# Moving part of the dense layer's window statistics from the vector engine to the scalar engine

A Trainium2 kernel in raw Bass, reviewed for correctness before it was run.

## The reference

~~~python
import numpy as np
import jax
import jax.numpy as jnp
def _softmax(x, axis=-1):
    return jax.nn.softmax(x, axis=axis)
def _gelu(x):
    return jax.nn.gelu(x, approximate=True)
def _silu(x):
    return jax.nn.silu(x)
def _sigmoid(x):
    return jax.nn.sigmoid(x)
def _layernorm(x, axis=-1, eps=1e-5):
    m = jnp.mean(x, axis=axis, keepdims=True)
    v = jnp.var(x, axis=axis, keepdims=True)
    return (x - m) / jnp.sqrt(v + eps)
def _scatter_add(tgt, idx, src, axis=0):
    return tgt.at[idx].add(src)
def _segment_sum(src, seg, n):
    return jax.ops.segment_sum(src, seg, n)
kernel_name = 'mk_conv_preact_d4_conv_nchw32_7b67e4'
def setup_inputs(seed: int = 0):
    np.random.seed(seed)
    _w = jnp.asarray
    def _rec_inputs():
        import jax
        import jax.numpy as jnp
        _gk = jax.random.key(seed)
        x = -0.0001329 + 0.9999 * jax.random.normal(jax.random.fold_in(_gk, 1), (8, 32, 384, 384), jnp.float32)
        return x
    x = _rec_inputs()
    def _L0_conv_setup():
        import jax, jax.numpy as jnp
        import numpy as np
        from jax import lax
        B, C, H, W = (16, 32, 384, 384)
        NK = 32
        K = 3
        HID = 128
        key = jax.random.key(seed)
        ks = jax.random.split(key, 5)
        x = jax.random.normal(ks[0], (B, C, H, W), dtype=jnp.float32)
        w1 = jax.random.normal(ks[1], (C, HID), dtype=jnp.float32) * (1.0 / np.sqrt(C))
        b1 = jnp.zeros((HID,), dtype=jnp.float32)
        w2 = jax.random.normal(ks[2], (HID, NK * K * K), dtype=jnp.float32) * (1.0 / np.sqrt(HID))
        b2 = jnp.zeros((NK * K * K,), dtype=jnp.float32)
        return {'x': x, 'w1': w1, 'b1': b1, 'w2': w2, 'b2': b2}
    _L0_conv_all = _L0_conv_setup()
    _L0_conv_in = {k: v for k, v in _L0_conv_all.items() if k in ('w1', 'b1', 'w2', 'b2', )}
    del _L0_conv_all
    def _L1_conv_setup():
        import jax, jax.numpy as jnp
        import numpy as np
        from jax import lax
        def ste_sign(t):
            return t + lax.stop_gradient(jnp.sign(t) - t)
        key = jax.random.key(seed)
        kx, kw = jax.random.split(key)
        x = jax.random.normal(kx, (8, 32, 384, 384), dtype=jnp.float32)
        W = jax.random.normal(kw, (32, 32, 3, 3), dtype=jnp.float32)
        return {'x': x, 'W': W}
    _L1_conv_all = _L1_conv_setup()
    _L1_conv_in = {k: v for k, v in _L1_conv_all.items() if k in ('W', )}
    del _L1_conv_all
    def _L2_conv_setup():
        import jax, jax.numpy as jnp
        import numpy as np
        from jax import lax
        B, C, H, W = (16, 32, 384, 384)
        NK = 32
        K = 3
        HID = 128
        key = jax.random.key(seed)
        ks = jax.random.split(key, 5)
        x = jax.random.normal(ks[0], (B, C, H, W), dtype=jnp.float32)
        w1 = jax.random.normal(ks[1], (C, HID), dtype=jnp.float32) * (1.0 / np.sqrt(C))
        b1 = jnp.zeros((HID,), dtype=jnp.float32)
        w2 = jax.random.normal(ks[2], (HID, NK * K * K), dtype=jnp.float32) * (1.0 / np.sqrt(HID))
        b2 = jnp.zeros((NK * K * K,), dtype=jnp.float32)
        return {'x': x, 'w1': w1, 'b1': b1, 'w2': w2, 'b2': b2}
    _L2_conv_all = _L2_conv_setup()
    _L2_conv_in = {k: v for k, v in _L2_conv_all.items() if k in ('w1', 'b1', 'w2', 'b2', )}
    del _L2_conv_all
    def _L3_conv_setup():
        import jax, jax.numpy as jnp
        import numpy as np
        from jax import lax
        B, C, H, W = (16, 32, 384, 384)
        NK = 32
        K = 3
        HID = 128
        key = jax.random.key(seed)
        ks = jax.random.split(key, 5)
        x = jax.random.normal(ks[0], (B, C, H, W), dtype=jnp.float32)
        w1 = jax.random.normal(ks[1], (C, HID), dtype=jnp.float32) * (1.0 / np.sqrt(C))
        b1 = jnp.zeros((HID,), dtype=jnp.float32)
        w2 = jax.random.normal(ks[2], (HID, NK * K * K), dtype=jnp.float32) * (1.0 / np.sqrt(HID))
        b2 = jnp.zeros((NK * K * K,), dtype=jnp.float32)
        return {'x': x, 'w1': w1, 'b1': b1, 'w2': w2, 'b2': b2}
    _L3_conv_all = _L3_conv_setup()
    _L3_conv_in = {k: v for k, v in _L3_conv_all.items() if k in ('w1', 'b1', 'w2', 'b2', )}
    del _L3_conv_all
    return {
        "x": x,
        "L0_conv_w1": _L0_conv_in["w1"],
        "L0_conv_b1": _L0_conv_in["b1"],
        "L0_conv_w2": _L0_conv_in["w2"],
        "L0_conv_b2": _L0_conv_in["b2"],
        "L1_conv_W": _L1_conv_in["W"],
        "L2_conv_w1": _L2_conv_in["w1"],
        "L2_conv_b1": _L2_conv_in["b1"],
        "L2_conv_w2": _L2_conv_in["w2"],
        "L2_conv_b2": _L2_conv_in["b2"],
        "L3_conv_w1": _L3_conv_in["w1"],
        "L3_conv_b1": _L3_conv_in["b1"],
        "L3_conv_w2": _L3_conv_in["w2"],
        "L3_conv_b2": _L3_conv_in["b2"],
    }
def reference(x, L0_conv_w1, L0_conv_b1, L0_conv_w2, L0_conv_b2, L1_conv_W, L2_conv_w1, L2_conv_b1, L2_conv_w2, L2_conv_b2, L3_conv_w1, L3_conv_b1, L3_conv_w2, L3_conv_b2):
    import jax
    import jax.numpy as jnp
    def _L0_conv_ref(x, w1, b1, w2, b2):
        import jax, jax.numpy as jnp
        import numpy as np
        from jax import lax
        B, C, H, W = (16, 32, 384, 384)
        NK = 32
        K = 3
        HID = 128
        b, c, h, w = x.shape
        pooled = x.mean(axis=(2, 3))
        hdn = jax.nn.relu(pooled @ w1 + b1)
        kernels = (hdn @ w2 + b2).reshape(b, NK, K, K)
        xg = x[:, :NK].reshape(1, b * NK, h, w)
        wgt = kernels.reshape(b * NK, 1, K, K)
        pad = K // 2
        out = lax.conv_general_dilated(xg, wgt, window_strides=(1, 1), padding=[(pad, pad), (pad, pad)], feature_group_count=b * NK, dimension_numbers=('NCHW', 'OIHW', 'NCHW'))
        return out.reshape(b, NK, h, w)
    def _L1_conv_ref(x, W):
        import jax, jax.numpy as jnp
        import numpy as np
        from jax import lax
        def ste_sign(t):
            return t + lax.stop_gradient(jnp.sign(t) - t)
        xb = ste_sign(x)
        wb = ste_sign(W)
        out = lax.conv_general_dilated(xb, wb, window_strides=(1, 1), padding=[(1, 1), (1, 1)], dimension_numbers=('NCHW', 'OIHW', 'NCHW'))
        return out
    def _L2_conv_ref(x, w1, b1, w2, b2):
        import jax, jax.numpy as jnp
        import numpy as np
        from jax import lax
        B, C, H, W = (16, 32, 384, 384)
        NK = 32
        K = 3
        HID = 128
        b, c, h, w = x.shape
        pooled = x.mean(axis=(2, 3))
        hdn = jax.nn.relu(pooled @ w1 + b1)
        kernels = (hdn @ w2 + b2).reshape(b, NK, K, K)
        xg = x[:, :NK].reshape(1, b * NK, h, w)
        wgt = kernels.reshape(b * NK, 1, K, K)
        pad = K // 2
        out = lax.conv_general_dilated(xg, wgt, window_strides=(1, 1), padding=[(pad, pad), (pad, pad)], feature_group_count=b * NK, dimension_numbers=('NCHW', 'OIHW', 'NCHW'))
        return out.reshape(b, NK, h, w)
    def _L3_conv_ref(x, w1, b1, w2, b2):
        import jax, jax.numpy as jnp
        import numpy as np
        from jax import lax
        B, C, H, W = (16, 32, 384, 384)
        NK = 32
        K = 3
        HID = 128
        b, c, h, w = x.shape
        pooled = x.mean(axis=(2, 3))
        hdn = jax.nn.relu(pooled @ w1 + b1)
        kernels = (hdn @ w2 + b2).reshape(b, NK, K, K)
        xg = x[:, :NK].reshape(1, b * NK, h, w)
        wgt = kernels.reshape(b * NK, 1, K, K)
        pad = K // 2
        out = lax.conv_general_dilated(xg, wgt, window_strides=(1, 1), padding=[(pad, pad), (pad, pad)], feature_group_count=b * NK, dimension_numbers=('NCHW', 'OIHW', 'NCHW'))
        return out.reshape(b, NK, h, w)
    def _gn(v, G=16, eps=1e-5):
        B_, C_, H_, W_ = v.shape
        g = v.reshape(B_, G, C_ // G, H_, W_)
        m = jnp.mean(g, axis=(2, 3, 4), keepdims=True)
        s = jnp.var(g, axis=(2, 3, 4), keepdims=True)
        return ((g - m) / jnp.sqrt(s + eps)).reshape(v.shape)
    def _ln_c(v, eps=1e-6):
        m = jnp.mean(v, axis=1, keepdims=True)
        s = jnp.var(v, axis=1, keepdims=True)
        return (v - m) / jnp.sqrt(s + eps)
    def _ln_t(v, eps=1e-5):
        m = jnp.mean(v, axis=-1, keepdims=True)
        s = jnp.var(v, axis=-1, keepdims=True)
        return (v - m) / jnp.sqrt(s + eps)
    def _to_tokens(v):
        B_, C_, H_, W_ = v.shape
        return v.reshape(B_, C_, H_ * W_).transpose(0, 2, 1)
    def _from_tokens(t, like):
        B_, C_, H_, W_ = like.shape
        return t.transpose(0, 2, 1).reshape(B_, C_, H_, W_)
    x = x + _L0_conv_ref(_gn(x), L0_conv_w1, L0_conv_b1, L0_conv_w2, L0_conv_b2)
    x = x + _L1_conv_ref(_gn(x), L1_conv_W)
    x = x + _L2_conv_ref(_gn(x), L2_conv_w1, L2_conv_b1, L2_conv_w2, L2_conv_b2)
    x = x + _L3_conv_ref(_gn(x), L3_conv_w1, L3_conv_b1, L3_conv_w2, L3_conv_b2)
    return x
_drawn_inputs = setup_inputs
def setup_inputs(seed=0):
    import zlib
    import numpy as np
    out = dict(_drawn_inputs(seed))
    spreads = {'L0_conv_b1': (0.0, 0.1),
     'L0_conv_b2': (0.0, 0.1),
     'L2_conv_b1': (0.0, 0.736),
     'L2_conv_b2': (0.0, 0.497),
     'L3_conv_b1': (0.0, 0.712),
     'L3_conv_b2': (0.0, 0.469)}
    factors = {'L2_conv_w1': 64.0, 'L2_conv_w2': 4.727, 'L3_conv_w1': 64.0, 'L3_conv_w2': 4.706}
    for name, (base, spread) in spreads.items():
        noise = np.random.default_rng([zlib.crc32(name.encode()), seed]).standard_normal(out[name].shape)
        drawn = base * np.exp(spread * noise) if base else spread * noise
        out[name] = jnp.asarray(drawn.astype(out[name].dtype))
    for name, factor in factors.items():
        out[name] = (out[name] * factor).astype(out[name].dtype)
    return out
~~~

## The kernel before

This version passed the check below.

Parts that the change does not touch are left out, as marked.

~~~python
from contextlib import ExitStack
import numpy as np
import concourse.bass as bass
from concourse import mybir
from concourse.alu_op_type import AluOpType as ALU
ACT = mybir.ActivationFunctionType
AX = mybir.AxisListType
F32 = mybir.dt.float32
F16 = mybir.dt.float16
BF16 = mybir.dt.bfloat16
F8 = mybir.dt.float8e4
U8 = mybir.dt.uint8
B, C, H, W = 8, 32, 384, 384
HID = 128
TAPS = 9
S = 16
R = 8
CH = 1
P = S * CH * R
HV = C // CH
G = H // R
WS = W // S
N = G * WS
THIRDS = 3
KN = N // THIRDS
LAYERS = 4
DENSE = 1
DEPTHWISE = [0, 2, 3]
ND = len(DEPTHWISE)
GN_EPS = 1e-5
PAIRS = C // 2
STEP_MEANS, STEP_VAR, STEP_TAPS = PAIRS - 4, PAIRS - 3, PAIRS - 2
AHEAD_FIRST = 8
AHEAD_ACT = [(AHEAD_FIRST + i, i % 2) for i in range(PAIRS)]
AHEAD_WITH = [2, 6, 9, 13]
AHEAD_DVE = [(AHEAD_FIRST + PAIRS + n, 2) for n in range(len(AHEAD_WITH))]
AHEAD_LATE = [(AHEAD_FIRST + PAIRS + len(AHEAD_WITH) + n, (0, 2, 1)[n % 3]) for n in range(4)]
AHEAD = AHEAD_ACT + AHEAD_DVE + AHEAD_LATE
AHEAD_SLOTS = 3
LATE_WITH = [0, 1, 2, 4]
ARRIVE_WITH = [7, 8, 10, 11]
DVE_AHEAD = C - len(AHEAD_ACT)
LOAD_WITH = [g + (3 if 2 * g < AHEAD_FIRST else 7) for g in range(PAIRS)]
BATCH_PAIRS = 2
BATCHES = PAIRS // BATCH_PAIRS
BATCH_CH = 2 * BATCH_PAIRS
HALO_SLOTS = 3
W_CHUNKS = 2
TOP, BOTTOM, LEFT, RIGHT, CORNERS, ONES_ROW = 0, 16, 32, 40, 48, 52
HALF = P // 2
SP_COPIES = 8
POOL_COPIES = 8
SUBS = 32
WINDOWS = 6
WROWS = G // WINDOWS
WN = WROWS * WS
PITCH = WS + 1
PLANE = (WROWS + 2) * PITCH
STAGED = (G + 2) * PITCH
GROUPS = 4
D_SLOTS = 3
D_HALVES = 2
D_CH = C // D_HALVES
D_LAST = WINDOWS * D_HALVES - 1
D_BY_DVE = [D_LAST - 4, D_LAST - 2]
D_BY_POOL = [n for n in range(D_LAST) if n not in D_BY_DVE]
A_HALO = 0
A_W = A_HALO + HALO_SLOTS * BATCH_PAIRS * N * 4
A_STAGE = A_W + W_CHUNKS * (BATCH_CH + BATCH_PAIRS) * P * 4
A_END = A_STAGE + 2 * (BATCH_CH * STAGED + 4)
SIGN_BYTES = SUBS * PLANE + 64
A_SIGN = 0
A_DSTAGE = A_SIGN + 2 * SIGN_BYTES
A_D = A_DSTAGE + SUBS * WN * 2
A_DENSE_END = A_D + D_SLOTS * D_CH * WN * 2
ARENA = max(A_END, A_DENSE_END)
STAGE_BYTES = BATCH_CH * STAGED + 4
C_ONES = 0
C_SEL = C_ONES + P
C_OUTSIDE = C_SEL + ND * P
C_INSIDE = C_OUTSIDE + 4
C_DENSE = C_INSIDE + 4
C_MASKS = C_DENSE + 16 * TAPS
C_KEPT = C_DENSE
M_TY, M_TX = 3 * R, 3 * 4
M_BAND = 2 * (M_TY + M_TX) + 1
MASKS = M_BAND + 2 * P
C_ALL = C_MASKS + MASKS
def places():
    p = np.arange(P)
    center = [(q % R, q // R) for q in p]
    halo = {}
# ... lines 93 to 102 left out
def shape_constants():
# ... lines 104 to 140 left out
    for q in range(P):
        a, b = q // 64, q // 32 % 2
        for a_out in range(2):
            for b_out in range(2):
                for kind in range(4):
                    di = (1 if a_out else -1) if kind in (1, 3) else 0
                    dj = (1 if b_out else -1) if kind in (2, 3) else 0
                    dy, dx = 2 * di + a - a_out, 2 * dj + b - b_out
                    if abs(dy) <= 1 and abs(dx) <= 1:
# ... lines 150 to 152 left out
def act_channels(s, li):
    if li == 0:
        return [c for c in range(C) if c % BATCH_CH < 2] if s == 0 else [c for c, _ in AHEAD_ACT]
    return []
def dve_channels(s, li):
    if li == 0:
        return [c for c in range(C) if c % BATCH_CH >= 2] if s == 0 else []
    return list(range(C))
def stat_count(channels, s, li):
    return sum(len(channels(t, m)) for t in range(s + 1) for m in range(ND) if (t, m) <= (s, li))
def evictor(d, g, k):
    return "dve" if d % ND == 0 and k != 1 else "act"
def conv_preact_kernel(nc, x, w1, b1, w2, b2, w_dense, consts, out):
    ctx = ExitStack()
    with ctx:
        def sb(name, shape, dt):
            return ctx.enter_context(nc.sbuf_tensor(name, shape, dt))
        def sem(name):
            return ctx.enter_context(nc.semaphore(name))
# ... lines 172 to 190 left out
        newton = sb("newton", [P, C], F32)
        pooled = sb("pooled", [P, C], F32)
        fill = sb("fill", [P, 2, 4, PAIRS], F32)
        hid_sum = sb("hid_sum", [HID, 1], F32)
        hidden = sb("hidden", [HID, P], F32)
        halo_taps = sb("halo_taps", [P, PAIRS, TAPS], F32)
        tap_sum = sb("tap_sum", [P, PAIRS], F32)
        dense_stats = sb("dense_stats", [P, C, WINDOWS, 6], F32)
        sums = sb("sums", [P, PAIRS, THIRDS], F32)
        neg_parts = sb("neg_parts", [P, THIRDS], F32)
        neg_mean = sb("neg_mean", [P, PAIRS], F32)
        acc = ctx.enter_context(nc.psum_tensor("acc", [P, 8, 512], F32))
        signs = nc.dram_tensor("signs", [P, C, STAGED // 2], F16, kind="Internal").ap()
        dense_out = nc.dram_tensor("dense_out", [WINDOWS, P, C, WN], F16, kind="Internal").ap()
        def part(start, size, dt):
            return arena[:, start // 4:(start + size) // 4].bitcast(dt)
        halo = arena[:, A_HALO // 4:A_W // 4].rearrange("p (k q n) -> p k q n", k=HALO_SLOTS, q=BATCH_PAIRS)
        w_all = arena[:, A_W // 4:A_STAGE // 4]
        w_center = w_all[:, 0:W_CHUNKS * BATCH_CH * P].rearrange("p (k c m) -> p k c m", k=W_CHUNKS, c=BATCH_CH)
        w_halo = w_all[:, W_CHUNKS * BATCH_CH * P:].rearrange("p (k q m) -> p k q m", k=W_CHUNKS, q=BATCH_PAIRS)
        ahead = [part(A_STAGE + k * N * 4, N * 4, F32) for k in range(2)] + [dense_stats[:].rearrange("p c w s -> p (c w s)")]
        stage_bytes = part(A_STAGE, 2 * STAGE_BYTES, F8)
        stage = [stage_bytes[:, k * STAGE_BYTES:k * STAGE_BYTES + BATCH_CH * STAGED]
                 .rearrange("p (c g w) -> p c g w", c=BATCH_CH, w=PITCH) for k in range(2)]
        sign_in = [part(A_SIGN + k * SIGN_BYTES, SIGN_BYTES, F8) for k in range(2)]
        sign_pairs = [part(A_SIGN + k * SIGN_BYTES, SIGN_BYTES, F16) for k in range(2)]
        d_stage = part(A_DSTAGE, SUBS * WN * 2, F16).rearrange("p (u n) -> p u n", u=SUBS)
        d_in = part(A_D, D_SLOTS * D_CH * WN * 2, F16).rearrange("p (k c n) -> p k c n", k=D_SLOTS, c=D_CH)
        raw = dense_stats[:].rearrange("p c w s -> p (c w s)")[:, 0:C * TAPS]
        raw_masks = arena[:, A_STAGE // 4:A_STAGE // 4 + MASKS]
        dense_taps = arena[:, A_END // 4:A_END // 4 + 16 * TAPS]
        ones = cst[:, C_ONES:C_ONES + P]
        ps_gmean = acc[:, 6, 0:C]
        ps_half = acc[:, 6, C:2 * C]
        ps_var = acc[:, 6, 2 * C:3 * C]
        ps_sign = acc[:, 6, 3 * C:3 * C + PAIRS * THIRDS].rearrange("p (g k) -> p g k", k=THIRDS)
        ps_taps = acc[:, 7, 0:C * TAPS]
        spread_c = acc[:, 7, C * TAPS:C * TAPS + BATCH_CH * 4 * R].rearrange("p (c x i) -> p c x i", x=4, i=R)
        spread_h = acc[:, 7, C * TAPS + BATCH_CH * 4 * R:C * TAPS + (BATCH_CH + BATCH_PAIRS) * 4 * R]\
            .rearrange("p (q x i) -> p q x i", x=4, i=R)
        taps = acc[:, 6, 3 * C + PAIRS * THIRDS:3 * C + PAIRS * THIRDS + C * TAPS].rearrange("p (c t) -> p c t", t=TAPS)
        turned_c = turned_all[:, 0:12 * C].rearrange("p (c y x) -> p c y x", y=3, x=4)
        turned_h = turned_all[:, 12 * C:].rearrange("p (c y x) -> p c y x", y=3, x=4)
        spare = arena[:, A_END // 4 + 16 * TAPS:]
        channel_parts = spare[:, 0:(THIRDS + 1) * 6].rearrange("p (k s) -> p k s", s=6)
        pair_stats = spare[:, (THIRDS + 1) * 6:][:, 0:4 * THIRDS * 6].rearrange("p (t e k s) -> p t e k s", t=2, e=2, k=THIRDS)
        params_in = sem("params_in")
        dense_in = sem("dense_in")
        cleared = sem("cleared")
        masks_ready = sem("masks_ready")
        setup_done = sem("setup_done")
        loaded = [sem(f"loaded{g}") for g in range(PAIRS)]
        stored = [sem(f"stored{g}") for g in range(PAIRS)]
        ahead_in = [sem(f"ahead_in{k}") for k in range(AHEAD_SLOTS)]
        act_stat = sem("act_stat")
# ... lines 246 to 251 left out
        var_ready = sem("var_ready")
        std_ready = sem("std_ready")
        fill_ready = sem("fill_ready")
        hidden_ready = sem("hidden_ready")
        taps_ready = sem("taps_ready")
        center_ready = sem("center_ready")
        halo_w_ready = sem("halo_w_ready")
        acc_full = [sem(f"acc_full{k}") for k in range(THIRDS)]
        acc_free = [sem(f"acc_free{k}") for k in range(THIRDS)]
        halo_sides = [sem(f"halo_sides{k}") for k in range(HALO_SLOTS)]
        halo_corners = [sem(f"halo_corners{k}") for k in range(HALO_SLOTS)]
        border_done = sem("border_done")
        ring_ready = sem("ring_ready")
        stage_clean = sem("stage_clean")
        sign_half = sem("sign_half")
        neg_sum_ready = sem("neg_sum_ready")
        neg_seen = sem("neg_seen")
        sign_ready = sem("sign_ready")
        sign_out = [sem(f"sign_out{k}") for k in range(2)]
        sign_loaded = [sem(f"sign_loaded{k}") for k in range(2)]
        dense_full = sem("dense_full")
        dense_seen = sem("dense_seen")
        d_written = [sem(f"d_written{k}") for k in range(2)]
        d_loaded = [sem(f"d_loaded{k}") for k in range(D_SLOTS)]
        d_added = sem("d_added")
        d_added_dve = sem("d_added_dve")
        d_added_last = sem("d_added_last")
        dve_link = sem("dve_link")
        act_link = sem("act_link")
        pool_link = sem("pool_link")
        LINEAR = [(TOP, S, 7, R, -WS), (BOTTOM, S, 0, R, WS), (LEFT, R, (S - 1) * R, 1, -1), (RIGHT, R, 0, 1, 1)]
        CORNER = [(CORNERS, 1, P - 1, 1, -WS - 1), (CORNERS + 1, 1, R - 1, 1, -WS + 1),
                  (CORNERS + 2, 1, (S - 1) * R, 1, WS - 1), (CORNERS + 3, 1, 0, 1, WS + 1)]
        def copy_halo(eng, kinds, bt, done):
            slot, first = bt % HALO_SLOTS, bt % BATCHES * BATCH_CH
            d = bt // BATCHES
            of = x[d // ND].rearrange("p c g w -> p c (g w)") if d % ND == 0 else y
            for row, n, source, step, move in kinds:
                size = N - abs(move)
                d0, s0 = max(-move, 0), max(move, 0)
                for odd in range(2):
                    at = odd * HALF + row
                    eng.dma_start(
                        halo[at:at + n, slot, :, d0:d0 + size],
                        of[source:source + (n - 1) * step + 1:step, first + odd:first + odd + 3:2, s0:s0 + size])\
                        .then_inc(done[slot], 16)
        def wait_evicted(eng, pairs):
            for k in range(THIRDS):
                eng.wait_ge(acc_free[k], pairs)
        def wait_ahead(eng, s, entry):
            slot = entry[1]
            order = [e for e in AHEAD if e[1] == slot]
            eng.wait_ge(ahead_in[slot], 16 * (s * len(order) + order.index(entry) + 1))
        def load(eng, s, g):
            at = slice(2 * g, 2 * g + 2)
# ... lines 307 to 326 left out
        def wait_added(eng, s, n):
            if n in D_BY_DVE:
                eng.wait_ge(d_added_dve, s * len(D_BY_DVE) + D_BY_DVE.index(n) + 1)
            else:
                eng.wait_ge(d_added, s * (len(D_BY_POOL) + 1) + D_BY_POOL.index(n) + 1)
        def wait_all_added(eng, s):
# ... lines 333 to 335 left out
        def add_dense(n, first, count):
            w, half = n // D_HALVES, n % D_HALVES
            at = y[:, half * D_CH + first:half * D_CH + first + count, w * WN:(w + 1) * WN]
            return at, d_in[:, n % D_SLOTS, first:first + count]
        def wait_dense_loaded(eng, s, n):
            eng.wait_ge(d_loaded[n % D_SLOTS], 16 * 2 * (s * (WINDOWS * D_HALVES // D_SLOTS) + n // D_SLOTS + 1))
        def wait_halo_source(eng, bt):
            d, b = bt // BATCHES, bt % BATCHES
# ... lines 344 to 353 left out
        def _(sp):
# ... lines 355 to 357 left out
            def load_signs(s, w):
                done = s * WINDOWS + w
                if w >= 2:
                    sp.wait_ge(dense_full, 4 * GROUPS * (done - 1))
# ... lines 362 to 368 left out
            def load_dense(s, w):
                for k in range(2):
                    sp.wait_ge(d_written[k], 64 * (s * WINDOWS + w + 1))
                for half in range(D_HALVES):
                    n = w * D_HALVES + half
                    if n >= D_SLOTS:
                        wait_added(sp, s, n - D_SLOTS)
                    for a in range(2):
                        src = dense_out[w, a * 64:(a + 1) * 64, half * D_CH:(half + 1) * D_CH, :]
                        sp.dma_start(d_in[a:P:2, n % D_SLOTS].rearrange("p c n -> p (c n)"),
                                     src.rearrange("(i j) c n -> j i (c n)", j=S)).then_inc(d_loaded[n % D_SLOTS], 16)
# ... lines 380 to 384 left out
            for s in range(B):
# ... lines 386 to 393 left out
                load_signs(s, 1)
                for w in range(WINDOWS):
                    if w + 2 < WINDOWS:
                        load_signs(s, w + 2)
                    load_dense(s, w)
# ... lines 399 to 428 left out
        def _(pool):
# ... lines 430 to 442 left out
            def write_signs(s, b):
                pool.wait_ge(sign_ready, s * PAIRS + (b + 1) * BATCH_PAIRS)
                first = A_STAGE + (b % 2) * STAGE_BYTES
                src = part(first, STAGE_BYTES, F16)[:, 0:BATCH_CH * STAGED // 2]
                for a in range(2):
                    to = signs[a * 64:(a + 1) * 64, b * BATCH_CH:(b + 1) * BATCH_CH, :]
# ... lines 449 to 474 left out
            for s in range(B):
                for li in range(ND):
                    first = (s * ND + li) * BATCHES
                    if li == 1:
                        for n in D_BY_POOL + [D_LAST]:
                            wait_dense_loaded(pool, s, n)
                            to, add = add_dense(n, *((0, D_CH) if n < D_LAST else (D_CH // 2, D_CH // 2)))
                            nc.gpsimd.tensor_tensor(to, add, to, ALU.add).then_inc(d_added, 1)
                        for b in range(HALO_SLOTS):
                            corners(first + b)
                    if li == 1 or s == 0 and li == 0:
                        border(first)
                        border(first + 1)
                    else:
                        border(first + 1)
                    follows = li == 1 or li == 2 and s < B - 1
# ... lines 491 to 502 left out
        def _(act):
# ... lines 504 to 521 left out
            def channel_stats(c, src, scaled):
                link(nc.scalar.activation(scaled, src, ACT.Identity, scale=1.0 / N, accum_out=agg_x[:, c, 0:1]))
                nc.scalar.activation(scaled, scaled, ACT.Square, bias=agg_x[:, c, 0:1], scale=-float(N),
                                     accum_out=agg_x[:, c, 1:2]).then_inc(act_stat, 1)
            def ahead_stats(s, i):
                c, slot = AHEAD_ACT[i]
# ... lines 528 to 532 left out
            def evict(d, g):
                for k in range(THIRDS):
                    if evictor(d, g, k) == "act":
                        act.wait_ge(acc_full[k], 2 * (d * PAIRS + g + 1))
                        nc.scalar.activation(
                            y[:, 2 * g:2 * g + 2, k * KN:(k + 1) * KN], acc[:, 2 * k:2 * k + 2, 0:KN], ACT.Identity,
                            accum_out=sums[:, g, k:k + 1] if d % ND == 0 else None).then_inc(acc_free[k], 1)
            def pair_signs(s, g):
                act.wait_ge(neg_sum_ready, s * PAIRS + g + 1)
                nc.scalar.activation(neg_parts[:], ps_sign[:, g, :], ACT.Identity, scale=-1.0 / N,
                                     accum_out=neg_mean[:, g:g + 1]).then_inc(neg_seen, 1)
                act.wait_ge(neg_seen, s * PAIRS + g + 1)
                b = g // BATCH_PAIRS
# ... lines 546 to 549 left out
                for c in range(2):
                    to = stage[b % 2][:, g % BATCH_PAIRS * 2 + c, 1:1 + G, 0:WS]
                    last = nc.scalar.activation(to, y[:, 2 * g + c, :].rearrange("p (g w) -> p g w", w=WS),
                                                ACT.Sign, bias=neg_mean[:, g:g + 1], saturate=False)
                last.then_inc(sign_ready, 1)
            def dense(s):
                for w in range(WINDOWS):
                    for bi in range(GROUPS):
                        n = (s * WINDOWS + w) * GROUPS + bi
                        half = bi // 2
                        if bi % 2 == 0:
                            act.wait_ge(d_written[half], 64 * (s * WINDOWS + w))
                        for part_ in range(2):
                            act.wait_ge(dense_full, 4 * n + 2 * (part_ + 1))
                            bank = 4 * (n % 2) + 2 * part_
                            to = d_stage[:, bi * 8 + part_ * 4:bi * 8 + part_ * 4 + 4, :]
                            nc.scalar.activation(to.rearrange("p u n -> p (u n)"), acc[:, bank:bank + 2, 0:KN],
                                                 ACT.Copy).then_inc(dense_seen, 1)
                        if bi % 2 == 1:
                            act.wait_ge(dense_seen, 2 * (n + 1))
                            for a in range(2):
                                for b in range(2):
                                    q, p2 = 64 * a + 32 * b, 64 * a + b + 32 * half
                                    act.dma_start(
                                        dense_out[w, p2:p2 + 31:2].rearrange("u c n -> c u n"),
                                        d_stage[q:q + 32, half * 16:(half + 1) * 16, :]).then_inc(d_written[half], 16)
                for k in range(2):
                    act.wait_ge(d_written[k], 64 * WINDOWS * (s + 1))
                act.wait_ge(dense_seen, 2 * GROUPS * WINDOWS * (s + 1))
                nc.scalar.activation(arena[:, A_HALO // 4:A_W // 4],
                                     cst[:, 0:1].to_broadcast([P, (A_W - A_HALO) // 4]),
                                     ACT.Identity, scale=float(2 * P)).then_inc(ring_ready, 1)
            act.wait_ge(params_in, 16 * (3 + 4 * ND))
            act.wait_ge(masks_ready, 1)
            for n, c in enumerate(act_channels(0, 0)):
                act.wait_ge(loaded[c // 2], 16)
                channel_stats(c, y[:, c, :], ahead[n % 2])
            root(0)
            for s in range(B):
                d = s * ND
                for g in range(PAIRS):
                    evict(d, g)
                    if s > 0 and PAIRS + g in LOAD_WITH:
                        load_next(act, s - 1, LOAD_WITH.index(PAIRS + g))
                    if g > 0:
                        pair_signs(s, g - 1)
                pair_signs(s, PAIRS - 1)
                dense(s)
                root(d + 1)
                for g in range(PAIRS):
                    evict(d + 1, g)
                    if s < B - 1:
                        ahead_stats(s, g)
                root(d + 2)
                for g in range(PAIRS):
                    evict(d + 2, g)
                    store(act, s, g)
# ... lines 607 to 612 left out
        def _(dve):
            links = [0]
            def link(ins):
                ins.then_inc(dve_link, 1)
                links[0] += 1
                dve.wait_ge(dve_link, links[0])
            term = dense_stats[:].rearrange("p c w s -> p (c w s)")[:, C * TAPS:2 * C * TAPS]
            raw3 = raw.rearrange("p (o t) -> p o t", t=TAPS)
            term3 = term.rearrange("p (o t) -> p o t", t=TAPS)
            dve.wait_ge(params_in, 16 * (3 + 4 * ND))
            nc.vector.tensor_copy(masks[:], raw_masks[:, 0:M_BAND])
            nc.vector.tensor_copy(near[:].rearrange("p k m -> p (k m)"), raw_masks[:, M_BAND:MASKS])\
                .then_inc(masks_ready, 1)
            nc.vector.memset(acc[:, 7, :], 0.0)
            dve.wait_ge(dense_in, 16 * 4)
            link(nc.vector.tensor_scalar(term, raw, 0.0, None, ALU.is_lt))
            link(nc.vector.scalar_tensor_tensor(raw, raw, 0.0, term, ALU.is_gt, ALU.subtract))
            for a in range(2):
                for b in range(2):
                    for kind in range(4):
# ... lines 633 to 635 left out
                        at = (2 * a + b) * C
                        to = wd_center[:, at:at + C] if kind == 0 else wd_side[:, a, b, kind - 1, :]
                        link(nc.vector.tensor_reduce(spread[:], term3, AX.X, ALU.add))
                        link(nc.vector.tensor_copy(to, spread[:], saturate=False))
            link(nc.vector.memset(turned_all[:], 0.0))
            dve.sem_inc(setup_done, 2)
            mask = {"c": (masks[:, 0:M_TY], masks[:, M_TY:M_TY + M_TX], near[:, 0]),
                    "h": (masks[:, M_TY + M_TX:2 * M_TY + M_TX], masks[:, 2 * M_TY + M_TX:2 * (M_TY + M_TX)],
# ... lines 644 to 661 left out
            def center_weights(d, chunk, parts=1):
                slot = chunk % W_CHUNKS
                before = (d * BATCHES + chunk - W_CHUNKS + 1) * BATCH_PAIRS
                if before > 0:
                    dve.wait_ge(acc_full[THIRDS - 1], 2 * before)
                by_row("c", turned_c[:, chunk * BATCH_CH:(chunk + 1) * BATCH_CH], spread_c, BATCH_CH)
                step = BATCH_CH // parts
# ... lines 669 to 675 left out
            def channel_stats(c, src, done):
                parts = channel_parts[:, 0:THIRDS, :]
                for k in range(THIRDS):
                    last = nc.vector.bn_stats(parts[:, k, :], src[:, k * KN:(k + 1) * KN])
                link(last)
                both = channel_parts[:, THIRDS, 0:2]
                link(nc.vector.bn_aggr(both, parts.rearrange("p k s -> p (k s)")))
                nc.vector.tensor_copy(agg_x[:, c, 0:1], both[:, 0:1])
                link(nc.vector.tensor_scalar(agg_x[:, c, 1:2], both[:, 1:2], float(N), None, ALU.mult))
                dve.sem_inc(done, 1)
            def ahead_stats(s, entry):
                c, slot = entry
                wait_ahead(dve, s, entry)
                channel_stats(c, ahead[slot], dve_ahead)
            by_tap = ps_taps.rearrange("p (c t) -> p c t", t=TAPS)
            def deviations(d):
                li = d % ND
                of = agg_x if li == 0 else agg
                dve.wait_ge(means_ready, d + 1)
                link(nc.vector.tensor_tensor(newton[:], of[:, :, 0], ps_gmean, ALU.subtract))
                link(nc.vector.tensor_tensor(spread[:], newton[:], newton[:], ALU.mult))
                nc.vector.scalar_tensor_tensor(spread[:], of[:, :, 1], 1.0 if li == 2 else 1.0 / N, spread[:],
                                               ALU.mult, ALU.add).then_inc(spread_ready, 1)
                link(nc.vector.tensor_copy(gmean[:], ps_gmean))
# ... lines 700 to 703 left out
            def variances(d):
                dve.wait_ge(group_var_ready, d + 1)
                nc.vector.tensor_scalar(var[:], ps_var, 1.0, GN_EPS, ALU.mult, ALU.add).then_inc(var_ready, 1)
            def hidden_layer(d):
                li = d % ND
                dve.wait_ge(std_ready, d + 1)
                link(nc.vector.reciprocal(rstd[:], std[:]))
                link(nc.vector.scalar_tensor_tensor(newton[:], rstd[:], -0.5, rstd[:], ALU.mult, ALU.mult))
# ... lines 712 to 714 left out
                link(nc.vector.scalar_tensor_tensor(newton[:], w1_sb[:, li, :], 1.0, pooled[:], ALU.mult, ALU.mult,
                                                    accum_out=hid_sum[:]))
                nc.vector.tensor_scalar(hidden[:], hid_sum[:].to_broadcast([HID, P]), b1_sb[:, li:li + 1], 0.0,
                                        ALU.add, ALU.max).then_inc(hidden_ready, 1)
# ... lines 719 to 724 left out
            def first_centers(d):
                dve.wait_ge(taps_ready, d + 1)
                turn_centers(slice(0, BATCH_CH))
                center_weights(d, 0, BATCH_PAIRS)
# ... lines 729 to 743 left out
            def evict(d, g):
                li = d % ND
                for k in range(THIRDS):
                    if evictor(d, g, k) == "dve":
                        dve.wait_ge(acc_full[k], 2 * (d * PAIRS + g + 1))
                        at = y[:, 2 * g:2 * g + 2, k * KN:(k + 1) * KN]
                        if li == 0:
                            nc.vector.tensor_scalar(at, acc[:, 2 * k:2 * k + 2, 0:KN], 1.0, None, ALU.mult, ALU.add,
                                                    accum_out=sums[:, g, k:k + 1]).then_inc(acc_free[k], 1)
                        else:
                            nc.vector.tensor_copy(at, acc[:, 2 * k:2 * k + 2, 0:KN]).then_inc(acc_free[k], 1)
            def pair_parts(d, g):
                for k in range(THIRDS):
                    dve.wait_ge(acc_free[k], d * PAIRS + g + 1)
                    for e in range(2):
                        last = nc.vector.bn_stats(pair_stats[:, g % 2, e, k, :], y[:, 2 * g + e, k * KN:(k + 1) * KN])
                return last
            def pair_aggregate(g):
                for e in range(2):
                    last = nc.vector.bn_aggr(agg[:, 2 * g + e, :],
                                             pair_stats[:, g % 2, e].rearrange("p k s -> p (k s)"))
                return last
            def depthwise(d):
                s, li = d // ND, d % ND
# ... lines 768 to 773 left out
                for g in range(PAIRS):
                    chunk = g // BATCH_PAIRS + 1
                    if chunk < BATCHES:
                        if g % BATCH_PAIRS == 0:
                            center_weights(d, chunk)
                        else:
                            halo_weights(chunk)
                    evict(d, g)
# ... lines 782 to 786 left out
                    if li == 2 and s < B - 1:
                        if g in LATE_WITH:
                            ahead_stats(s, AHEAD_LATE[LATE_WITH.index(g)])
                        elif g in ARRIVE_WITH:
                            pair = ARRIVE_WITH.index(g)
                            dve.wait_ge(loaded[pair], 16 * (s + 2))
                            for c in (2 * pair, 2 * pair + 1):
                                channel_stats(c, y[:, c], dve_ahead)
                        if g == STEP_MEANS:
                            deviations(d + 1)
                        if g == STEP_VAR:
                            variances(d + 1)
                            hidden_layer(d + 1)
                        if g == STEP_TAPS:
                            first_centers(d + 1)
                            first_halos()
                if d % ND == 1:
                    link(pair_parts(d, PAIRS - 1))
                    link(pair_aggregate(PAIRS - 1))
                    dve.sem_inc(dve_stat, C)
            def window_stats(w, chans):
                for c in chans:
                    last = nc.vector.bn_stats(dense_stats[:, c, w, :], y[:, c, w * WN:(w + 1) * WN])
                return last
            def dense(s):
                for n in range(D_LAST - 1):
                    w, half = n // D_HALVES, n % D_HALVES
                    if n + 1 in D_BY_DVE:
                        half = 1
                        n += 1
                        wait_dense_loaded(dve, s, n)
                        to, add = add_dense(n, 0, D_CH)
                        nc.vector.tensor_tensor(to, add, to, ALU.add).then_inc(d_added_dve, 1)
                    elif n in D_BY_DVE:
                        half = 0
                        n -= 1
                    wait_added(dve, s, n)
                    window_stats(w, range(half * D_CH, (half + 1) * D_CH))
                w = WINDOWS - 1
                wait_dense_loaded(dve, s, D_LAST)
                nc.vector.memset(acc[:, 7, C * TAPS:C * TAPS + (BATCH_CH + BATCH_PAIRS) * 4 * R], 0.0)
                to, add = add_dense(D_LAST, 0, D_CH // 2)
                nc.vector.tensor_tensor(to, add, to, ALU.add).then_inc(d_added_last, 1)
                dve.wait_ge(d_added_last, s + 1)
                window_stats(w, range(D_CH, D_CH + D_CH // 2))
                wait_added(dve, s, D_LAST - 1)
                window_stats(w, range(D_CH))
                wait_all_added(dve, s)
                link(window_stats(w, range(D_CH + D_CH // 2, C)))
                of = dense_stats[:].rearrange("p c w (e k) -> p c (w e) k", k=3)
                means, spreads = of[:, :, :, 1], of[:, :, :, 2]
                mean, spread_of = agg[:, :, 0], agg[:, :, 1]
                link(nc.vector.tensor_reduce(mean, means, AX.X, ALU.add))
                link(nc.vector.tensor_scalar(mean, mean, 1.0 / (2 * WINDOWS), None, ALU.mult))
                link(nc.vector.tensor_tensor(means, means, mean.unsqueeze(2).to_broadcast([P, C, 2 * WINDOWS]),
                                             ALU.subtract))
                link(nc.vector.scalar_tensor_tensor(means, means, float(WN // 2), means, ALU.mult, ALU.mult))
                link(nc.vector.tensor_tensor(spreads, spreads, means, ALU.add))
                link(nc.vector.tensor_reduce(spread_of, spreads, AX.X, ALU.add))
                dve.sem_inc(dve_stat, C)
            for c in dve_channels(0, 0):
                dve.wait_ge(loaded[c // 2], 16)
                channel_stats(c, y[:, c], dve_stat)
            for s in range(B):
                for li in range(ND):
                    if li == 1:
                        dense(s)
                    depthwise(s * ND + li)
        @block.tensor
        def _(pe):
            pe.wait_ge(setup_done, 2)
            def both(src):
                pairs = src.rearrange("p (g e) -> p g e", e=2)
                return [pairs[:, :, e].unsqueeze(2).to_broadcast([P, PAIRS, 2]) for e in range(2)]
            def turn_over(bank, count):
                for _ in range(count):
                    nc.tensor.matmul(acc[:, bank, 0:KN], ones, cst[:, C_SEL:C_SEL + KN], start=True, stop=True)
            def group_sums(to, src):
                for e, cols in enumerate(both(src)):
                    last = nc.tensor.matmul(to, ones, cols, start=e == 0, stop=e == 1)
                return last
            def means(d):
                s, li = d // ND, d % ND
                of = (agg_x if li == 0 else agg)[:, :, 0]
                pe.wait_ge(act_stat, stat_count(act_channels, s, li))
                pe.wait_ge(dve_stat, stat_count(dve_channels, s, li))
# ... lines 873 to 880 left out
            def tap_products(d):
# ... lines 882 to 884 left out
                nc.tensor.matmul(ps_taps, hidden[:], w2_sb[:, li, :], start=False, stop=True).then_inc(taps_ready, 1)
            def sign_sums(s, g, rows, first, last):
                ins = nc.tensor.matmul(ps_sign[:, g, :], ones[rows], sums[rows, g, :], start=first, stop=last)
                ins.then_inc(neg_sum_ready if last else sign_half, 1)
            def sign_wait(s, g):
                wait_evicted(pe, s * ND * PAIRS + g + 1)
                if s * PAIRS + g > 0:
                    pe.wait_ge(neg_seen, s * PAIRS + g)
            def depthwise(d):
# ... lines 894 to 911 left out
                for g in range(PAIRS):
# ... lines 913 to 918 left out
                    def half_centers(turn, k):
                        for half in range(2):
                            odd = half ^ turn
                            at = slice(half * HALF, (half + 1) * HALF)
                            nc.tensor.matmul(acc[:, 2 * k + odd, 0:KN], w_center[at, slot, 2 * q + odd, :],
                                             y[at, 2 * g + odd, k * KN:(k + 1) * KN],
# ... lines 925 to 973 left out
            def dense(s):
                for k in range(THIRDS):
                    pe.wait_ge(acc_free[k], (s * ND + 1) * PAIRS)
                pe.wait_ge(neg_seen, (s + 1) * PAIRS)
                for w in range(WINDOWS):
                    pe.wait_ge(sign_loaded[w % 2], 64 * (s * (WINDOWS // 2) + w // 2 + 1))
                    for bi in range(GROUPS):
                        n = (s * WINDOWS + w) * GROUPS + bi
                        if n >= 2:
                            pe.wait_ge(dense_seen, 2 * (n - 1))
# ... lines 984 to 1005 left out
def kernel(**inputs):
# ... lines 1007 to 1018 left out
    aps = {name: nc.dram_tensor(name, a.shape, mybir.dt.from_np(a.dtype), kind="ExternalInput").ap()
           for name, a in arrays.items()}
    out = nc.dram_tensor("out", (B, P, HV, G, WS), F32, kind="ExternalOutput").ap()
# ... lines 1022 to 1027 left out
~~~

## The change

The change shortens the vector engine's tail in the dense layer. The scalar engine takes over the statistics of channels 0 to 11 in window 4, using an Identity pass whose accumulator gives the mean and a Square pass whose accumulator gives the squared deviations. Both results go straight into `dense_stats` in the layout that `bn_stats` leaves. The vector engine then fills in the odd half (same mean, zero spread) and combines all windows as before.

~~~diff
--- before.py
+++ after.py
@@ -61,8 +61,9 @@
 D_SLOTS = 3
 D_HALVES = 2
 D_CH = C // D_HALVES
 D_LAST = WINDOWS * D_HALVES - 1
+D_ACT = 12
 D_BY_DVE = [D_LAST - 4, D_LAST - 2]
 D_BY_POOL = [n for n in range(D_LAST) if n not in D_BY_DVE]
 A_HALO = 0
 A_W = A_HALO + HALO_SLOTS * BATCH_PAIRS * N * 4
@@ -214,8 +215,9 @@
                  .rearrange("p (c g w) -> p c g w", c=BATCH_CH, w=PITCH) for k in range(2)]
         sign_in = [part(A_SIGN + k * SIGN_BYTES, SIGN_BYTES, F8) for k in range(2)]
         sign_pairs = [part(A_SIGN + k * SIGN_BYTES, SIGN_BYTES, F16) for k in range(2)]
         d_stage = part(A_DSTAGE, SUBS * WN * 2, F16).rearrange("p (u n) -> p u n", u=SUBS)
+        d_scratch = part(A_DSTAGE, D_ACT * WN * 4, F32).rearrange("p (c n) -> p c n", c=D_ACT)
         d_in = part(A_D, D_SLOTS * D_CH * WN * 2, F16).rearrange("p (k c n) -> p k c n", k=D_SLOTS, c=D_CH)
         raw = dense_stats[:].rearrange("p c w s -> p (c w s)")[:, 0:C * TAPS]
         raw_masks = arena[:, A_STAGE // 4:A_STAGE // 4 + MASKS]
         dense_taps = arena[:, A_END // 4:A_END // 4 + 16 * TAPS]
@@ -275,8 +277,9 @@
         d_loaded = [sem(f"d_loaded{k}") for k in range(D_SLOTS)]
         d_added = sem("d_added")
         d_added_dve = sem("d_added_dve")
         d_added_last = sem("d_added_last")
+        d_act_stats = sem("d_act_stats")
         dve_link = sem("dve_link")
         act_link = sem("act_link")
         pool_link = sem("pool_link")
         LINEAR = [(TOP, S, 7, R, -WS), (BOTTOM, S, 0, R, WS), (LEFT, R, (S - 1) * R, 1, -1), (RIGHT, R, 0, 1, 1)]
@@ -575,8 +578,19 @@
                                         d_stage[q:q + 32, half * 16:(half + 1) * 16, :]).then_inc(d_written[half], 16)
                 for k in range(2):
                     act.wait_ge(d_written[k], 64 * WINDOWS * (s + 1))
                 act.wait_ge(dense_seen, 2 * GROUPS * WINDOWS * (s + 1))
+                w = WINDOWS - 2
+                wait_added(act, s, w * D_HALVES)
+                for c in range(D_ACT):
+                    last = nc.scalar.activation(d_scratch[:, c], y[:, c, w * WN:(w + 1) * WN], ACT.Identity,
+                                                scale=1.0 / WN, accum_out=dense_stats[:, c, w, 1:2])
+                link(last)
+                for c in range(D_ACT):
+                    last = nc.scalar.activation(d_scratch[:, c], y[:, c, w * WN:(w + 1) * WN], ACT.Square,
+                                                bias=dense_stats[:, c, w, 1:2], scale=-1.0,
+                                                accum_out=dense_stats[:, c, w, 2:3])
+                last.then_inc(d_act_stats, 1)
                 nc.scalar.activation(arena[:, A_HALO // 4:A_W // 4],
                                      cst[:, 0:1].to_broadcast([P, (A_W - A_HALO) // 4]),
                                      ACT.Identity, scale=float(2 * P)).then_inc(ring_ready, 1)
             act.wait_ge(params_in, 16 * (3 + 4 * ND))
@@ -820,9 +834,9 @@
                     elif n in D_BY_DVE:
                         half = 0
                         n -= 1
                     wait_added(dve, s, n)
-                    window_stats(w, range(half * D_CH, (half + 1) * D_CH))
+                    window_stats(w, range(D_ACT if n == (WINDOWS - 2) * D_HALVES else half * D_CH, (half + 1) * D_CH))
                 w = WINDOWS - 1
                 wait_dense_loaded(dve, s, D_LAST)
                 nc.vector.memset(acc[:, 7, C * TAPS:C * TAPS + (BATCH_CH + BATCH_PAIRS) * 4 * R], 0.0)
                 to, add = add_dense(D_LAST, 0, D_CH // 2)
@@ -832,8 +846,11 @@
                 wait_added(dve, s, D_LAST - 1)
                 window_stats(w, range(D_CH))
                 wait_all_added(dve, s)
                 link(window_stats(w, range(D_CH + D_CH // 2, C)))
+                dve.wait_ge(d_act_stats, s + 1)
+                nc.vector.memset(dense_stats[:, 0:D_ACT, w - 1, 5], 0.0)
+                link(nc.vector.tensor_copy(dense_stats[:, 0:D_ACT, w - 1, 4], dense_stats[:, 0:D_ACT, w - 1, 1]))
                 of = dense_stats[:].rearrange("p c w (e k) -> p c (w e) k", k=3)
                 means, spreads = of[:, :, :, 1], of[:, :, :, 2]
                 mean, spread_of = agg[:, :, 0], agg[:, :, 1]
                 link(nc.vector.tensor_reduce(mean, means, AX.X, ALU.add))
~~~

## The check

The check is the build for the chip, then a run in the instruction-level simulator with its race detector on. The run must end, and the outputs must be finite and agree with the reference within bounds. The ways it can end:

A. it passes
B. a data race: two accesses to the same memory (SBUF, PSUM or DRAM) that nothing orders, a PSUM bank conflict among them
C. a semaphore race: a wait that different increments can meet, or an increment or clear that is not ordered with a wait and can change what the wait sees
D. deadlock or hang: instructions wait on each other for ever, whether the build finds the cycle, the simulator stops, or the run times out
E. NaN or inf turns up in an output or on the way
F. wrong values: finite, but they differ from the reference by more than the check allows
G. a read of memory that was never written or still holds another tile's data, or an access out of bounds
H. the build refuses the kernel: no space, an operand or instruction that the hardware rules do not allow, or a check of the builder such as low-precision accumulation
I. the chip stops the program with an error

## The review, before the run

**Sizes.** `WN` is 192 and `N` is 1152. `A_DSTAGE` is 16128, `A_W` is 27648 and `A_D` is 28416. `d_scratch` takes 12·192·4 = 9216 bytes, that is 16128 to 25344. It lies inside `d_stage`, clear of `d_in` and of the weights at `A_W`. It also lies wholly inside the halo ring, bytes 0 to 27648.

**`d_scratch` against `d_stage`.** The output DMAs that read `d_stage` are finished by `act.wait_ge(d_written[k], 64 * WINDOWS * (s + 1))`: four DMAs of 16 per half per window. The scalar engine's own writes are finished by `act.wait_ge(dense_seen, 2 * GROUPS * WINDOWS * (s + 1))`. Both waits precede the new code. Safe.

**First pass against second pass.** Both write `d_scratch[:, c]`, and the second reads the first's accumulator as its bias. `link(last)` stands between them, and completion is in order. Safe.

**Second pass against the ring fill.** The Square activations write bytes 16128 to 25344. The next instruction on the engine fills `arena[:, A_HALO // 4:A_W // 4]`, which covers all of those bytes. The Square loop ends with `last.then_inc(d_act_stats, 1)`, and the scalar engine never waits on `d_act_stats`; only the vector engine does. The `dense_seen` wait now stands before the new writes, so it does not cover them.

This is a write after a write on one engine with no semaphore between. The kernel elsewhere does not rely on issue order for this:
- The start-up statistics alternate `ahead[n % 2]` as scratch.
- `pair_stats` has two slots.
- The new code gives each of the 12 channels its own scratch row where one would have held discarded output.

If the detector treats same-engine accesses as unordered until a semaphore is waited for, this pair is reported at s = 0. The bytes themselves would probably come out right. The back-to-back matmuls of `turn_over` into one bank show that this is tolerated for the tensor engine, but that says little about the scalar engine. This place deserves the least trust.

**`y` in window 4.** `wait_added(act, s, 8)` takes the `d_added` branch, because 8 is not in `D_BY_DVE` = [7, 9]. Its index in `D_BY_POOL` is 7, so the wait is for 10s + 8. The Pool engine makes 10 increments per image, in order. n = 8 is the only add to window 4, channels 0 to 15. Safe.

**`dense_stats`.** The scalar engine writes columns 1 and 2 of channels 0 to 11 in window 4. The vector engine's `bn_stats` for n = 8 now starts at channel 12, also through the swapped order where n = 9 becomes 8. The bytes are disjoint. `dve.wait_ge(d_act_stats, s + 1)` matches one increment per image and precedes the copy and the reduction. Columns 0 and 3 stay unwritten there, but only 1, 4, 2 and 5 are read. Reuse as `ahead[2]` is separated by the chain through means, taps and `acc_full`.

**Deadlock.** The scalar engine waits for Pool add 8. That needs load 8, which needs add 5 and `d_written` for window 4, already issued. None of these needs `ring_ready` of this image or `d_act_stats`. No cycle.

**Numerics.** The Identity pass with scale 1/192 accumulates the mean. The Square pass with scale −1 and the mean as bias accumulates the sum of squared deviations over 192 elements. With the mean in slots 1 and 4, the combine adds 2·96·(m_w − m)². Slots 2 and 5 hold the whole spread and zero. Correct. The accumulator output overwrites its target, as the existing `agg_x` use shows.

**Build.** Shapes are [P, 192] on both sides, all fp32. One more semaphore leaves the count under the 256 on the core, of which some are reserved.

Chances: A 0.36, B 0.56, C 0.02, D 0.02, E 0.005, F 0.015, G 0.01, H 0.01, I 0.00.

Forecast: B

## The result

The version failed with a data race.

~~~text
RaceCondition: Single-core race (core 0)
WRITE(arena) without proper synchronization with prior op WRITE(arena) which is Activation instruction #225, but this WRITE is only synchronized with Activation instructions through #224.
Prior Instruction I-8448 : ACT Activation wait:S[act_link]>=17 out=[dt.float32@arena_set+4032:[[11712, 128], [1, 192]], dt.float32@dense_stats_set+26:[[1152, 128], [1, 1]]] in=[dt.float32@y_set+768:[[36864, 128], [1, 192]], dt.float32@dense_stats_set+25:[[1152, 128], [1, 1]], -1, 0] func=ActivationFunctionType.Square 
Current Instruction I-8460 : ACT Activation out=[dt.float32@arena_set:[[11712, 128], [1, 6912]]] in=[dt.float32@cst_set:[[520, 128], [0, 6912]], 0, 256, 0] func=ActivationFunctionType.Identity  update:S[ring_ready]++1
~~~

## The repair

A later version passed the same check. Against the failing version:

~~~diff
--- before.py
+++ after.py
@@ -584,18 +584,19 @@
                 for c in range(D_ACT):
                     last = nc.scalar.activation(d_scratch[:, c], y[:, c, w * WN:(w + 1) * WN], ACT.Identity,
                                                 scale=1.0 / WN, accum_out=dense_stats[:, c, w, 1:2])
                 link(last)
                 for c in range(D_ACT):
                     last = nc.scalar.activation(d_scratch[:, c], y[:, c, w * WN:(w + 1) * WN], ACT.Square,
                                                 bias=dense_stats[:, c, w, 1:2], scale=-1.0,
                                                 accum_out=dense_stats[:, c, w, 2:3])
                 last.then_inc(d_act_stats, 1)
+                act.wait_ge(d_act_stats, s + 1)
                 nc.scalar.activation(arena[:, A_HALO // 4:A_W // 4],
                                      cst[:, 0:1].to_broadcast([P, (A_W - A_HALO) // 4]),
                                      ACT.Identity, scale=float(2 * P)).then_inc(ring_ready, 1)
             act.wait_ge(params_in, 16 * (3 + 4 * ND))
             act.wait_ge(masks_ready, 1)
             for n, c in enumerate(act_channels(0, 0)):
                 act.wait_ge(loaded[c // 2], 16)
                 channel_stats(c, y[:, c, :], ahead[n % 2])
             root(0)
~~~

## Why

The fault is a write after a write on the scalar engine with no wait between the two. The change added a second loop of twelve Square activations, each writing `d_scratch[:, c]`. It was placed directly in front of the existing fill of `arena[:, A_HALO // 4:A_W // 4]`.

The bytes overlap. `A_DSTAGE` is 16128, so `d_scratch` covers bytes 16128 to 25344 of each partition. The fill covers bytes 0 to 27648, which is 6912 floats.

The tool's operands match. The prior write is at `arena_set+4032`, and 4032·4 = 16128, which is row 0 of `d_scratch`. Its bias is read at `dense_stats_set+25`, which is channel 0, window 4, column 1 (4·6 + 1). Its accumulator goes to +26, column 2. So instruction #225 is the Square of channel 0.

The trip can be counted. At start-up, `channel_stats` on the scalar engine calls `link` once for each of 16 channels, so the new `link(last)` waits for 17 in image 0. Any later image would need at least 18. The message shows `act_link` at 17, so this is s = 0. That takes the scalar engine's `link`, which is not printed, to count by one as the vector engine's does.

The order of events is as follows:
1. Twelve Identity activations run, and `link(last)` makes the engine wait for the twelfth. The twelfth comes just before #225, so this matches "only synchronized with Activation instructions through #224".
2. Twelve Squares write `d_scratch`. The last increments `d_act_stats`, but only the vector engine waits on that semaphore.
3. The fill writes the same bytes. The last completion the scalar engine has observed is still #224.

The detector reports the first of the Squares that conflict. The two waits that used to protect the fill, on `d_written` and `dense_seen`, now stand before the new writes and cannot cover them. The first pass needed no further wait, because the link covers it.

The repair is one line, `act.wait_ge(d_act_stats, s + 1)`, between the Square loop and the fill. `d_act_stats` rises by one per image, on the twelfth Square, so s + 1 is the exact count. Activations on this engine complete in order, so waiting for the last Square covers all twelve. No other line changed, and that version passed.

This is a cure. The fill now starts only after the scratch writes have completed, and `ring_ready` still follows the fill. The vector engine's wait on the same semaphore is unaffected. The statistics' layout, the vector engine's fill-in of columns 4 and 5, and the Pool wait have nothing to do with the fault.

Moving `d_scratch` out of the fill's range would also remove this overlap (not run). The evidence does not settle whether the bytes would ever have come out wrong, since the run stopped at the report.

## On a chip

Harm on a chip is unlikely but not shown either way. The Trainium skill's "ScalarE: Activation LUTs" gives about 0.83 ns per element, so the fill would reach byte 16128 more than 3 µs after it starts, and row 11 of `d_scratch` later still, behind Squares of 192 elements each. The skill's "VectorE: DVE Perf Modes" reports stale same-engine reads after a write, a ScalarE accumulator output among them, but nothing shown measures a ScalarE write after a write.

## The review in hindsight

The review was right and named the exact pair. The deciding step was noticing that "the scalar engine never waits on `d_act_stats`" and that "The `dense_seen` wait now stands before the new writes, so it does not cover them". With the byte ranges worked out, that is the tool's report in substance.

It kept 0.36 on a pass because it was unsure whether the detector orders one engine's writes by issue, and it used the start-up code only as a hint. That code could have been worked through. With `ahead[n % 2]`, the Identity of channel n + 2 reuses the slot of channel n only after the link of channel n + 1. That link waits for an instruction issued after the Square of channel n. So two slots and one link are just enough to order every write after a write there, which suggests that issue order alone was not relied on. The comparison with `turn_over` on the tensor engine was rightly given little weight.

## What to carry to other kernels

When new work is inserted between an existing wait and the instruction it protected, check whether the new work writes bytes that the instruction also writes. The old wait does not cover work placed after it. A semaphore increment on the last of several writes does not by itself order anything later on its own engine; look for a wait on that engine, on this semaphore or on something that completes only after those writes, or for an explicit drain. Scratch whose contents are thrown away still takes part in races if it overlaps a live buffer.
